# A change to a kernel

A Trainium2 kernel in Tile for eight cores. Each change is traced through the code before it is run; then its result is given, and at the end why.

## The inputs

From the reference program:

~~~python
kernel_name = 'mk_adaln_d1_jaxref_r4_500914'
~~~

The reference program's inputs, by name, type and shape, before any split over the cores:

~~~text
L0_attn_x: bfloat16 [4, 1024, 256]
L0_attn_norm_w: bfloat16 [256]
L0_attn_norm_b: bfloat16 [256]
L0_attn_in_proj_w: bfloat16 [256, 1024]
L0_attn_conv_w: bfloat16 [512, 4]
L0_attn_conv_b: bfloat16 [512]
L0_attn_x_proj_w: bfloat16 [512, 160]
L0_attn_dt_proj_w: bfloat16 [128, 512]
L0_attn_dt_proj_b: bfloat16 [512]
L0_attn_A_log: bfloat16 [512, 16]
L0_attn_D_param: bfloat16 [512]
L0_attn_out_proj_w: bfloat16 [512, 256]
L0_ffn_Wp1: bfloat16 [256, 128]
L0_ffn_bp1: bfloat16 [128]
L0_ffn_Wp2: bfloat16 [128, 8]
L0_ffn_bp2: bfloat16 [8]
L0_ffn_W1: bfloat16 [8, 256, 512]
L0_ffn_b1: bfloat16 [8, 512]
L0_ffn_W2: bfloat16 [8, 512, 256]
L0_ffn_b2: bfloat16 [8, 256]
L0_ffn_Wo: bfloat16 [256, 256]
L0_ffn_bo: bfloat16 [256]
L0_c: bfloat16 [4, 256]
L0_wmod: bfloat16 [256, 1536]
~~~

## The kernel

This version passes the check below. Parts that the changes do not touch are left out, as marked.

~~~python
import concourse.bass as bass
import concourse.tile as tile
from concourse import mybir
from concourse.libnrt import (
    PhysicalAddress,
    get_dma_mask_from_physical,
    logical_to_physical_core_id,
)
BF = mybir.dt.bfloat16
F32 = mybir.dt.float32
U32 = mybir.dt.uint32
ALU = mybir.AluOpType
AF = mybir.ActivationFunctionType
ET = mybir.EngineType
L = 1024
NS = 16
def input_shard_spec():
    ab = ("core_a", "core_b")
    return {
        "L0_attn_x": (ab, None, None),
        "L0_c": (ab, None),
        "L0_attn_dt_proj_w": (None, "hbm"),
        "L0_attn_dt_proj_b": ("hbm",),
        "L0_attn_A_log": ("hbm", None),
        "L0_attn_D_param": ("hbm",),
    }
def _peer(arm, rank):
    lg = arm.logical - arm.logical % 8 + rank
    phys = logical_to_physical_core_id(lg % 128, arm.node_id_4, trn_type="TRN2")
    pa = PhysicalAddress.from_phys(phys, node_id=arm.node_id_4)
    mask = get_dma_mask_from_physical(arm.pa.phys, phys)
    return pa, mask
def kernel(tc, ins, outs):
    nc = tc.nc
    out = outs[0]
    I = {k[3:]: v[tuple(slice(None) for _ in v.shape)] for k, v in ins.items()}
    pid = nc.partition_id()
    j = pid % 2
    from contextlib import ExitStack
    es = ExitStack()
    with es:
        cst = es.enter_context(tc.sbuf_pool(name="cst", bufs=1))
        dram = es.enter_context(
            tc.tile_pool(name="dram", bufs=1, space=bass.MemoryType.DRAM)
        )
        def T(shape, dt, name, pool=None):
            return (pool or cst).tile(shape, dt, name=name)
        yr = [T([128, 528], BF, "yr%d" % t) for t in range(2)]
        CH = ((0, 1), (1, 2), (2, 3), (3, 4))
        every = [T([128, 7, b - a, 256], BF, "every%d" % a) for a, b in CH]
        xrv = [T([128, 512], BF, "xrv%d" % g) for g in range(2)]
        brv = [T([32, 512], BF, "brv%d" % g) for g in range(2)]
        xsn = [T([128, 512], BF, "xsn%d" % g) for g in range(2)]
        bsn = [T([32, 512], BF, "bsn%d" % g) for g in range(2)]
        cc = es.enter_context(
            tc.collective(
                replica_groups=[list(range(8))],
                shared_outs=[yr[0][:], yr[1][:]]
                + [a[:] for a in every]
                + [a[:] for a in xrv]
# ... lines 61 to 67 left out
        sem_b = cc.sems[8:10]
        scp = es.enter_context(tc.sbuf_pool(name="scanc", bufs=1))
        sp = es.enter_context(tc.sbuf_pool(name="scan", bufs=3))
        head = tc.sbuf_pool(name="head", bufs=1)
        hp = head.__enter__()
# ... lines 73 to 79 left out
        for a, b in ((0, 2), (2, 4)):
            nc.sync.dma_start(out=x_all[:, a:b, :], in_=xsrc[:, a:b, :])
        wmod = T([128, 2, 1536], BF, "wmod", hp)
        wmv = I["wmod"].rearrange("(k p) n -> p k n", p=128)
        nc.sync.dma_start(out=x_all[:, 4:8, :], in_=xsrc[:, 4:8, :])
        nc.scalar.dma_start(out=wmod[:, :, 0:512], in_=wmv[:, :, 0:512])
        in_w = T([128, 2, 256], BF, "in_w", hp)
# ... lines 87 to 90 left out
        HO = ((0, j * 256), (1, 256 - j * 256))
# ... lines 92 to 100 left out
        ident = T([128, 128], BF, "ident")
# ... lines 102 to 183 left out
        onec = T([128, 1], F32, "onec")
        nc.vector.memset(onec[:], 1.0)
        onesm = T([128, 128], F32, "onesm")
        nc.gpsimd.memset(onesm[:], 1.0 / 256.0)
        hnT = T([128, 2, 4 + L], BF, "hnT", hp)
        nc.vector.memset(hnT[:, :, 0:4], 0.0)
        csr = T([128, 2, 128], BF, "csr", hp)
        a1 = T([128, 256], BF, "a1", hp)
# ... lines 192 to 198 left out
        a2T = T([128, 2], F32, "a2T")
        negA = T([128, 2, NS], F32, "negA")
        st = T([128, 8, 6], F32, "st", hp)
        mv = T([128, 8, 2], F32, "mv", hp)
# ... lines 203 to 208 left out
        h_all = T([128, 8, 256], BF, "h_all", hp)
        hn = T([128, 8, 256], BF, "hn", hp)
        Wf = T([128, 4, 2, 256], BF, "Wf", hp)
        nwf = T([128, 2], F32, "nwf", hp)
        nbf = T([128, 2], F32, "nbf", hp)
        cbf = T([128, 2], F32, "cbf", hp)
        dtbf = T([128, 2], F32, "dtbf")
        dparf = T([128, 2], F32, "dparf", hp)
        u = T([128, 2, L], BF, "u")
        sres = T([128, 2, L], BF, "sres")
        BCT = T([32, L], BF, "BCT", hp)
        Bl = T([128, 8, NS], BF, "Bl")
        Blf = T([128, 8, 3], F32, "Blf")
        cdram = dram.tile([16, L], BF, name="cdram")
        delta = T([128, 2, L], BF, "delta")
        duT = T([128, 8, 256], BF, "duT")
        crep = T([128, NS, L], BF, "crep", scp)
        diagB = T([128, NS, 8, 128], BF, "diagB", scp)
        diagD = T([128, 2, 128], BF, "diagD")
        V = nc.vector
        def mod_mm(c0, n):
            pm = psw.tile([128, 512], F32, name="w")
            for k in range(2):
                nc.tensor.matmul(
                    pm[:, 0:n],
                    csr[:, k, :],
                    wmod[:, k, c0 : c0 + n],
                    start=(k == 0),
                    stop=(k == 1),
                )
            return pm
        def warmup(n):
            warm = psh.tile([128, 512], F32, name="pa", bufs=2)
            for _ in range(n):
                nc.tensor.matmul(
                    warm[:], csr[:, 0, :], wmod[:, 0, 0:512], start=True, stop=True
                )
        def bn_head(src, st, t):
            V.bn_stats(out=st[:, t, :], in_=src[:, t, :])
        def ag_head(st, mv, ts):
            for t in ts:
                V.bn_aggr(out=mv[:, t, :], in_=st[:, t, :])
        def rstd_head(mv, rs, g):
            gs = slice(4 * g, 4 * g + 4)
            nc.scalar.activation(rs[:, gs], mv[:, gs, 1], AF.Ln, bias=epsc[:])
            nc.scalar.activation(rs[:, gs], rs[:, gs], AF.Exp, scale=-0.5)
        def nmr_head(mv, rs, nm, g):
            gs = slice(4 * g, 4 * g + 4)
            V.scalar_tensor_tensor(
                nm[:, gs], mv[:, gs, 0], -1.0, rs[:, gs], op0=ALU.mult, op1=ALU.mult
            )
        def ts_on(eng, dst, src, mv, rs, t):
            eng.tensor_scalar(
                dst[:, t, :],
                src[:, t, :],
                mv[:, t, 0:1],
                rs[:, t : t + 1],
                op0=ALU.subtract,
                op1=ALU.mult,
            )
        def ts_act(dst, src, nm, rs, t):
            nc.scalar.activation(
                dst[:, t, :], src[:, t, :], AF.Identity,
                bias=nm[:, t : t + 1], scale=rs[:, t : t + 1],
            )
        def modul(g):
            hv = h_all[:, 4 * g : 4 * g + 4, :]
            V.tensor_tensor(
                hv, hv, a1[:].unsqueeze(1).to_broadcast([128, 4, 256]), op=ALU.mult
            )
            V.tensor_tensor(
                hv, hv, sa[:].unsqueeze(1).to_broadcast([128, 4, 256]), op=ALU.add
            )
        def conv_fold(t, k):
            osl = slice(128 * t, 128 * t + 128)
            cwt = cwr[:, 512 * t : 512 * t + 512].rearrange("p (o k) -> p k o", k=4)
            nc.gpsimd.tensor_tensor(
                Wf[:, :, k, osl],
                in_w[:, k, osl].unsqueeze(1).to_broadcast([128, 4, 128]),
                cwt,
                op=ALU.mult,
            )
        def GS(g):
            return slice(512 * g, 512 * g + 512)
        def transposes(g):
            for k in range(2):
                pt = psw.tile([128, 512], BF, name="w")
# ... lines 296 to 306 left out
                else:
                    V.tensor_scalar(
                        o, pt[:], nwf[:, k : k + 1], nbf[:, k : k + 1],
                        op0=ALU.mult, op1=ALU.add,
                    )
        def in_proj(g, t):
            px = psh.tile([128, 512], F32, name="pa" if t == 0 else "pb", bufs=2)
            for k in range(2):
                for tap in range(4):
                    o = 1 + tap + 512 * g
                    nc.tensor.matmul(
                        px[:],
                        Wf[:, tap, k, 128 * t : 128 * t + 128],
                        hnT[:, k, o : o + 512],
                        start=(k == 0 and tap == 0),
                        stop=(k == 1 and tap == 3),
                    )
            nc.scalar.activation(u[:, t, GS(g)], px[:], AF.Silu, bias=cbf[:, t : t + 1])
        def res_mm(g, t):
            px = psh.tile([128, 512], F32, name="pa", bufs=2)
            for k in range(2):
                nc.tensor.matmul(
                    px[:],
                    in_wr[:, k, 128 * t : 128 * t + 128],
                    hnT[:, k, 4 + 512 * g : 516 + 512 * g],
                    start=(k == 0),
                    stop=(k == 1),
                )
            return px
        def res_evac(g, t, px):
            nc.scalar.copy(out=sres[:, t, GS(g)], in_=px[:])
        pdc = {}
        def x_proj(g):
            pd = psh.tile([128, 512], F32, name="pd", bufs=1)
            for t in range(2):
                nc.tensor.matmul(
                    pd[:], xw[:, t, 0:128], u[:, t, GS(g)], start=(t == 0), stop=(t == 1)
                )
            V.tensor_copy(out=xsn[g][:], in_=pd[:])
            pc = psh.tile([32, 512], F32, name="pc", bufs=1)
            for t in range(2):
                nc.tensor.matmul(
                    pc[:], xw[:, t, 128:160], u[:, t, GS(g)], start=(t == 0), stop=(t == 1)
                )
            nc.scalar.copy(out=bsn[g][:], in_=pc[:])
            for arm in tc.SwitchCoreId([ET.Pool]):
                r = arm.logical % 8
                pa, mask = _peer(arm, r ^ 1)
                for dst, src, sem in ((xrv[g], xsn[g], sem_x[g]), (brv[g], bsn[g], sem_b[g])):
                    cc.remote_dma(
                        dst[:], src[:], remote_sem=sem, pid=pa.pnc,
                        routing_id=pa.rid, dma_engine_mask=mask,
                    )
                cc.wait_inc(sem_x[g], bin(mask).count("1"), acquire=[xrv[g][:]])
                cc.wait_inc(sem_b[g], bin(mask).count("1"), acquire=[brv[g][:]])
            pdc[g] = (pd, pc)
        def x_sum(g):
            V.tensor_tensor(xrv[g][:], pdc[g][0][:], xrv[g][:], op=ALU.add)
        def bc_sum(g):
            V.tensor_tensor(BCT[:, GS(g)], pdc[g][1][:], brv[g][:], op=ALU.add)
            nc.sync.dma_start(out=cdram[:, GS(g)], in_=BCT[16:32, GS(g)])
        def b_tr(g):
            pbl = psw.tile([128, 4, 32], BF, name="w")
            for b in range(4):
                nc.tensor.transpose(
                    pbl[:, b, :],
                    BCT[:, 512 * g + 128 * b : 512 * g + 128 * b + 128],
                    ident[0:32, 0:32],
                )
            return pbl
        def b_evac(g, pbl):
            V.tensor_copy(out=Bl[:, 4 * g : 4 * g + 4, :], in_=pbl[:, :, 0:16])
        def dt_mm(t, g, pool, name):
            pz = pool.tile([128, 512], F32, name=name, bufs=2)
            nc.tensor.matmul(
                pz[:], dtw[:, 128 * t : 128 * t + 128], xrv[g][:], start=True, stop=True
            )
            return pz
        def dt_act(t, g, pz):
            nc.scalar.activation(
                delta[:, t, GS(g)], pz[:], AF.Softplus, bias=dtbf[:, t : t + 1]
            )
        def du_mul(t, g):
            du = sp.tile([128, 512], BF, name="mm", bufs=5)
            V.tensor_tensor(du[:], delta[:, t, GS(g)], u[:, t, GS(g)], op=ALU.mult)
            return du
        def du_tr(du):
            pt = psw.tile([128, 512], BF, name="w")
            for b in range(4):
                nc.tensor.transpose(
                    pt[:, 128 * b : 128 * b + 128],
                    du[:, 128 * b : 128 * b + 128],
                    ident[:],
                )
            return pt
        def du_evac(t, g, pt):
            o = duT[:, 4 * g : 4 * g + 4, 128 * t : 128 * t + 128]
            i_ = pt[:].rearrange("p (b d) -> p b d", b=4)
            if t == 0:
                V.tensor_copy(out=o, in_=i_)
            else:
                nc.scalar.copy(out=o, in_=i_)
        def diag(n, g):
            nc.gpsimd.affine_select(
                out=diagB[:, n, 4 * g : 4 * g + 4, :],
                in_=Bl[:, 4 * g : 4 * g + 4, n : n + 1].to_broadcast([128, 4, 128]),
                compare_op=ALU.is_equal,
                fill=0.0,
                base=0,
                pattern=[[0, 4], [-1, 128]],
                channel_multiplier=1,
            )
        owg = T([128, 4, 256], BF, "owg")
# ... lines 420 to 437 left out
        def pre2():
            nc.scalar.copy(out=wp1f[:], in_=wp1[:])
            nc.scalar.copy(out=wp2f[:], in_=wp2[:])
            nc.scalar.copy(out=bp1f[:], in_=bp1[:])
            nc.scalar.copy(out=bp2f[:], in_=bp2[:])
            for k in range(2):
                nc.scalar.activation(
                    wp1a[:, k, :], wp1[:, k, :], AF.Identity, scale=a2T[:, k : k + 1]
                )
        def pre2b():
            pcm = psw.tile([128, 128], F32, name="w")
            for k in range(2):
                nc.tensor.matmul(
                    pcm[:], onesm[:], wp1a[:, k, :], start=(k == 0), stop=(k == 1)
                )
            pb1 = psw.tile([128, 1], F32, name="w")
            for k in range(2):
                nc.tensor.matmul(
                    pb1[:], wp1f[:, k, :], sbT[:, k : k + 1], start=(k == 0), stop=(k == 1)
                )
            return pcm, pb1
        def pre2c(pcm, pb1):
            nc.vector.tensor_tensor(
                wp1a[:], wp1a[:], pcm[:].unsqueeze(1).to_broadcast([128, 2, 128]),
                op=ALU.subtract,
            )
            nc.vector.tensor_tensor(bp1f[:], bp1f[:], pb1[:], op=ALU.add)
        def pre3():
            ptb = psw.tile([128, 6, 8], BF, name="w")
            for f in range(4):
                nc.tensor.transpose(
                    ptb[:, f, :], b1r[:, 128 * f : 128 * f + 128], ident[0:8, 0:8]
                )
            for f in range(2):
                nc.tensor.transpose(
                    ptb[:, 4 + f, :], b2r[:, 128 * f : 128 * f + 128], ident[0:8, 0:8]
                )
            return ptb
        def pre3b(ptb):
            nc.scalar.copy(out=b1T[:].rearrange("p e f -> p f e"), in_=ptb[:, 0:4, :])
            nc.scalar.copy(out=b2T[:].rearrange("p e f -> p f e"), in_=ptb[:, 4:6, :])
        def gate_vec(g_, gtmp):
            V.tensor_scalar(gtmp, g_, 0.0, 2.0, op0=ALU.is_ge, op1=ALU.mult)
            V.scalar_tensor_tensor(g_, g_, -1.0, g_, op0=ALU.mult, op1=ALU.max)
            V.tensor_scalar(g_, g_, 0.25, None, op0=ALU.max)
            V.scalar_tensor_tensor(g_, gtmp, -1.0, g_, op0=ALU.add, op1=ALU.mult)
# ... lines 484 to 498 left out
        nc.scalar.copy(out=sa[:], in_=pm[:, 0:256])
# ... lines 500 to 514 left out
        nc.scalar.copy(out=ga[:], in_=pm[:, 0:256])
        nc.scalar.copy(out=bgs[:], in_=pm[:, 256:512])
# ... lines 517 to 519 left out
        nc.scalar.copy(out=gb[:], in_=pm[:, 256:512])
        pcol = psw.tile([128, 2, 2], F32, name="w")
# ... lines 522 to 533 left out
        V.tensor_copy(out=nwf[:], in_=nw[:])
        V.tensor_copy(out=nbf[:], in_=nb[:])
# ... lines 536 to 539 left out
        V.tensor_copy(out=sbT[:], in_=pcol[:, 0, :])
# ... lines 541 to 549 left out
        V.tensor_copy(out=cbf[:], in_=cb[:])
        V.tensor_copy(out=dtbf[:], in_=dtb[:])
        V.tensor_copy(out=dparf[:], in_=dpar[:])
        for t in range(2):
            V.tensor_scalar(
                diagD[:, t, :], ident[:], dparf[:, t : t + 1], None, op0=ALU.mult
            )
        for t in range(4, 8):
            ts_on(V, hn, h_all, mv2, rs2, t)
        in_proj(0, 0)
        in_proj(0, 1)
        transposes(1)
        in_proj(1, 0)
        gate_vec(ga[:], gtmp[:])
        gab = ga[:].unsqueeze(1).to_broadcast([128, 4, 256])
        V.tensor_tensor(owg[:], ow[:], gab, op=ALU.mult)
        x_proj(0)
# ... lines 567 to 575 left out
        V.scalar_tensor_tensor(gb[:], gb[:], -1.0, gb[:], op0=ALU.mult, op1=ALU.max)
        V.tensor_scalar(gb[:], gb[:], 0.25, None, op0=ALU.max)
        for n in range(5):
            diag(n, 0)
# ... lines 580 to 582 left out
        r01 = res_mm(0, 1)
        res_evac(0, 1, r01)
        x_sum(1)
        bc_sum(1)
        dt_act(0, 1, dt_mm(0, 1, psh, "pb"))
        nc.scalar.preload_act_table_set("exp_and_others")
        for n in range(NS):
            nc.sync.dma_start(
                out=crep[:, n, :], in_=cdram[n : n + 1, :].to_broadcast([128, L])
            )
        du0 = du_mul(0, 0)
        r10 = res_mm(1, 0)
        pbl = b_tr(1)
        pt0 = du_tr(du0)
        du1 = du_mul(0, 1)
        b_evac(1, pbl)
        V.tensor_copy(out=Blf[:], in_=Bl[:, :, 13:16])
        r11 = res_mm(1, 1)
        du_evac(0, 0, pt0)
        pt1 = du_tr(du1)
        du_evac(0, 1, pt1)
        V.scalar_tensor_tensor(gb[:], gtmp[:], -1.0, gb[:], op0=ALU.add, op1=ALU.mult)
        for n in range(3):
            diag(n, 1)
        dA_first = sp.tile([128, L], F32, name="dA", bufs=4)
        nc.scalar.activation(dA_first[:], delta[:, 0, :], AF.Exp, scale=negA[:, 0, 0:1])
        res_evac(1, 0, r10)
        res_evac(1, 1, r11)
        ms_cm.__exit__(None, None, None)
        psh_cm.__exit__(None, None, None)
        head.__exit__(None, None, None)
        late = es.enter_context(tc.sbuf_pool(name="late", bufs=1, reuse_waits="tile"))
        psy_cm = tc.psum_pool(name="psy", bufs=1, reuse_waits="tile")
        psy = psy_cm.__enter__()
        psb_cm = tc.psum_pool(name="psb", bufs=2, reuse_waits="tile")
        psb = psb_cm.__enter__()
        w1 = T([128, 8, 2, 512], BF, "w1", late)
        nc.sync.dma_start(
            out=w1[:], in_=I["ffn_W1"].rearrange("e (k p) f -> p e k f", p=128)
        )
        w2 = T([128, 8, 4, 256], BF, "w2", late)
        nc.sync.dma_start(
            out=w2[:], in_=I["ffn_W2"].rearrange("e (k p) f -> p e k f", p=128)
        )
        ygo = [T([128, 512], BF, "ygo%d" % t) for t in range(2)]
        ygs = [T([128, 528], BF, "ygs%d" % t) for t in range(2)]
        def lhs(dt, sl):
            return ygo[dt][:, sl] if dt < 2 else yr[dt - 2][:, sl]
        def lhs_last(dt):
            return (ygs[dt] if dt < 2 else yr[dt - 2])[:, 527:528]
        def po_acc(dt, last=False, tiles=range(4)):
            for i in tiles:
                nc.tensor.matmul(
                    po[i // 2][:, i % 2, :],
                    lhs(dt, slice(128 * i, 128 * i + 128)),
                    owg[:, dt, :],
                    start=False,
                    stop=last and i % 2 == 1,
                )
        def po_init():
            for h in range(2):
                p = psw.tile([128, 2, 256], F32, name="w")
                po.append(p)
                for i in range(2):
                    nc.tensor.matmul(
                        p[:, i, :], ident[:], x_all[:, bass.ds(j * 4 + (2 * h + i), 1), :],
                        start=(i == 0), stop=False
                    )
                    nc.tensor.matmul(
                        p[:, i, :], ident[:], gah[:, 2 * h + i, :], start=False, stop=False
                    )
        def exchange(t):
            for arm in tc.SwitchCoreId([ET.Pool]):
                r = arm.logical % 8
                pa, mask = _peer(arm, r ^ 1)
                cc.remote_dma(
                    yr[t][:], ygs[t][:], remote_sem=sem_y[t], pid=pa.pnc,
                    routing_id=pa.rid, dma_engine_mask=mask,
                )
                cc.wait_inc(sem_y[t], bin(mask).count("1"), acquire=[yr[t][:]])
        ms_cm = tc.manual_schedule(
            engines={ET.Pool, ET.PE, ET.DVE, ET.Activation}
        )
        ms_cm.__enter__()
        LAG = 4
        DVE_N = (2, 4, 7, 11, 31)
        pys = [None, None]
        mms = {}
        def acc(s):
            t, n = divmod(s, NS)
            if n == 0:
                py = psy.tile([128, L], F32, name="py")
                pys[t] = py
                for g in range(2):
                    nc.tensor.matmul(
                        py[:, GS(g)], diagD[:, t, :], u[:, t, GS(g)], start=True, stop=False
                    )
            py = pys[t]
            for g in range(2):
                nc.tensor.matmul(
                    py[:, GS(g)], ident[:], mms[s][:, GS(g)],
                    start=False, stop=(n == NS - 1),
                )
        def gate(t, py):
            nc.vector.tensor_tensor(
                ygs[t][:, 0:512],
                py[:, bass.ds(512 - j * 512, 512)],
                sres[:, t, bass.ds(512 - j * 512, 512)],
                op=ALU.mult,
            )
            nc.vector.tensor_tensor(
                ygs[t][:, 512:528], py[:, 1008:1024], sres[:, t, 1008:1024], op=ALU.mult
            )
            nc.vector.tensor_tensor(
                ygo[t][:],
                py[:, bass.ds(j * 512, 512)],
                sres[:, t, bass.ds(j * 512, 512)],
                op=ALU.mult,
            )
        K = {}
        def diag_act(n, g):
            for b in range(4 * g, 4 * g + 4):
                nc.scalar.activation(
                    diagB[:, n, b, :], ident[:], AF.Copy, scale=Blf[:, b, n - 13 : n - 12]
                )
        def hooks(s):
            if 8 <= s < 14:
                diag_act(13 + (s - 8) // 2, s % 2)
            if s == 1:
                K["z"] = [dt_mm(1, g, psw, "w") for g in range(2)]
            if s == 2:
                nc.scalar.activation(gb3[:], gb[:], AF.Identity, scale=0.3)
            if s == 3:
                for g in range(2):
                    dt_act(1, g, K["z"][g])
            if s == 5:
                K["t0"] = du_tr(du_mul(1, 0))
            if s == 6:
                K["t1"] = du_tr(du_mul(1, 1))
            if s == 7:
                for t in range(2):
                    nc.scalar.activation(sres[:, t, :], sres[:, t, :], AF.Silu)
            if s == 9:
                du_evac(1, 0, K["t0"])
            if s == 10:
                du_evac(1, 1, K["t1"])
            if s == 16:
                K["tb"] = pre3()
            if s == 17:
                pre2()
            if s == 21:
                K["p"] = pre2b()
            if s == 22:
                pre2c(*K["p"])
            if s == 24:
                pbo = psw.tile([128, 256], F32, name="w")
                nc.tensor.matmul(pbo[:], one1[:], bo[:], start=True, stop=True)
                K["bo"] = pbo
            if s == 27:
                nc.scalar.copy(out=bob[:], in_=K["bo"][:])
            if s == 19:
                pre3b(K["tb"])
            if s == 16 + LAG:
                yb = sp.tile([128, L], BF, name="mm", bufs=5)
                nc.scalar.copy(out=yb[:], in_=pys[0][:])
                gate(0, yb)
            if s == 24 + LAG:
                po_init()
            if s == 25 + LAG:
                po_acc(0)
            if s == 26 + LAG:
                po_acc(2)
        for s in range(2 * NS):
            t, n = divmod(s, NS)
            if s == 0:
                dA = dA_first
            else:
                dA = sp.tile([128, L], F32, name="dA", bufs=4)
                nc.scalar.activation(
                    dA[:], delta[:, t, :], AF.Exp, scale=negA[:, t, n : n + 1]
                )
            last_dA = dA
            pbu = psb.tile([128, L], F32, name="pbu")
            if s >= 26:
                nc.tensor.matmul(
                    pbu[:, 0:512], ident[:], u[:, 0, 0:512], start=True, stop=True
                )
            for blk in range(8):
                nc.tensor.matmul(
                    pbu[:, 128 * blk : 128 * blk + 128],
                    duT[:, blk, 128 * t : 128 * t + 128],
                    diagB[:, n, blk, :],
                    start=True,
                    stop=True,
                )
            if s == 16 + LAG:
                hooks(s)
            if s >= LAG:
                acc(s - LAG)
            if s != 16 + LAG:
                hooks(s)
            hh = sp.tile([128, L], BF, name="hh", bufs=4)
            nc.vector.tensor_tensor_scan(
                out=hh[:],
                data0=dA[:],
                data1=pbu[:],
                initial=0.0,
                op0=ALU.mult,
                op1=ALU.add,
            )
            mm = sp.tile([128, L], BF, name="mm", bufs=5)
            mms[s] = mm
            eng = nc.vector if s in DVE_N else nc.gpsimd
            if s == 2 * NS - 1:
                for g in range(2):
                    V.tensor_tensor(
                        mm[:, GS(g)], hh[:, GS(g)], crep[:, n, GS(g)], op=ALU.mult
                    )
            else:
                eng.tensor_tensor(mm[:], hh[:], crep[:, n, :], op=ALU.mult)
            if t == 0 and n + 3 < 13:
                diag(n + 3, 1)
            if t == 0 and n + 5 < 13:
                diag(n + 5, 0)
            if s == 18 + LAG:
                exchange(0)
        for s in range(2 * NS - LAG, 2 * NS):
            if s == 2 * NS - 2:
                idle = psb.tile([128, L], F32, name="pbu")
                for _ in range(6):
                    nc.tensor.matmul(
                        idle[:, 0:512], ident[:], u[:, 0, 0:512], start=True, stop=True
                    )
            acc(s)
        nc.gpsimd.tensor_tensor(bgs[:], gb[:], bgs[:], op=ALU.mult)
        nc.gpsimd.tensor_tensor(bob[:], bob[:], gb3[:], op=ALU.mult)
        nc.gpsimd.tensor_tensor(gba2[:], gb[:], gba2[:], op=ALU.mult)
        gate(1, pys[1])
        exchange(1)
        ms_cm.__exit__(None, None, None)
        psb_cm.__exit__(None, None, None)
        psy_cm.__exit__(None, None, None)
        ps2 = es.enter_context(tc.psum_pool(name="ps2", bufs=1, reuse_waits="tile"))
        dumg = T([1, 1], F32, "dumg", late)
        nc.scalar.activation(dumg[:], last_dA[0:1, 0:1], AF.Gelu)
        mt_cm = tc.manual_schedule(
# ... lines 829 to 831 left out
        V = nc.vector
        xs_ = T([128, 2, 2], F32, "xs_", late)
        ms = T([128, 2], F32, "ms", late)
        vr = T([128, 1], F32, "vr", late)
        gr = T([128, 1], F32, "gr", late)
        mx = T([1, 8], F32, "mx", late)
        ix = T([1, 8], U32, "ix", late)
        nt = T([128, 4, 256], BF, "nt", late)
        st3 = T([128, 4, 6], F32, "st3", late)
        mv3 = T([128, 4, 2], F32, "mv3", late)
        rs3 = T([128, 4], F32, "rs3", late)
        nm3 = T([128, 4], F32, "nm3", late)
        rT = [T([128, 512], BF, "rT%d" % q, late) for q in range(2)]
        fin = [T([128, b - a, 256], BF, "fin%d" % a, late) for a, b in CH]
        h2T = [
            sp.tile([128, 2, 128 * (b - a)], BF, name="mm", bufs=5) for a, b in CH
        ]
        aT = [
            sp.tile([128, 4, 128 * (b - a)], BF, name="dA", bufs=4) for a, b in CH
        ]
        def warm2(n):
            w = ps2.tile([128, 512], F32, name="pF", bufs=3)
            for _ in range(n):
                nc.tensor.matmul(w[:], ident[:], u[:, 0, 0:512], start=True, stop=True)
        po_acc(1)
        plc = ps2.tile([128, 2], F32, name="pR")
        def plc_part(dts):
            for dt in dts:
                for k in range(2):
                    ks = slice(128 * k, 128 * k + 128)
                    if dt < 0:
                        l_ = x_all[:, 7, ks] if dt == -2 else gahl[:, ks]
                        r_ = ident[:, 127:128]
                    else:
                        l_ = owg[:, dt, ks]
                        r_ = lhs_last(dt)
# ... lines 868 to 872 left out
        lt = ps2.tile([1, 8], F32, name="pF", bufs=3)
        nc.tensor.matmul(lt[:], one1f[:], bp2f[:], start=True, stop=False)
        V.tensor_tensor(
            wog[:], wo[:], gb3[:].unsqueeze(1).to_broadcast([128, 2, 256]), op=ALU.mult
        )
        plc_part((3,))
        po_acc(3, last=True, tiles=(0, 1))
        V.tensor_copy(out=xs_[:, :, 0], in_=plc[:])
        V.tensor_tensor(xs_[:, :, 1], xs_[:, :, 0], xs_[:, :, 0], op=ALU.mult)
        rt = ps2.tile([128, 16], F32, name="pR")
# ... lines 883 to 887 left out
        rz = ps2.tile([128, 1], F32, name="pF", bufs=3)
# ... lines 889 to 892 left out
        def pv(i):
            return po[i // 2][:, i % 2, :]
        def bn(i):
            V.bn_stats(out=st3[:, i, :], in_=pv(i))
        def nt_dve(i):
            V.tensor_scalar(
                nt[:, i, :], pv(i), mv3[:, i, 0:1], rs3[:, i : i + 1],
                op0=ALU.subtract, op1=ALU.mult,
            )
        def nt_act(i):
            nc.scalar.activation(
                nt[:, i, :], pv(i), AF.Identity,
                bias=nm3[:, i : i + 1], scale=rs3[:, i : i + 1],
            )
        def tr(c):
            a, b = CH[c]
            p2 = ps2.tile([128, 2, 128 * (b - a)], BF, name="pT" if c == 0 else "pR", bufs=2 if c == 0 else 1)
            for i in range(a, b):
                for k in range(2):
                    nc.tensor.transpose(
                        p2[:, k, 128 * (i - a) : 128 * (i - a) + 128],
                        nt[:, i, 128 * k : 128 * k + 128],
                        ident[:],
                    )
            return p2
        def h2_evac(c, p2, on_act):
            for k in range(2):
                if on_act[k] is None:
                    continue
                if on_act[k]:
                    nc.scalar.activation(
                        h2T[c][:, k, :], p2[:, k, :], AF.Identity,
                        bias=sbT[:, k : k + 1], scale=a2T[:, k : k + 1],
                    )
                else:
                    V.tensor_scalar(
                        h2T[c][:, k, :], p2[:, k, :], a2T[:, k : k + 1], sbT[:, k : k + 1],
                        op0=ALU.mult, op1=ALU.add,
                    )
        base = [sp.tile([128, 2, 256], F32, name="dA", bufs=4) for _ in range(2)]
        def base_part(h):
            hs = slice(2 * h, 2 * h + 2)
            nc.gpsimd.tensor_tensor(
                base[h][:], nt[:, hs, :], gba2[:].unsqueeze(1).to_broadcast([128, 2, 256]),
                op=ALU.mult,
            )
            nc.gpsimd.tensor_tensor(
                base[h][:], base[h][:], bgs[:].unsqueeze(1).to_broadcast([128, 2, 256]),
                op=ALU.add,
            )
        def base_add(h):
            V.tensor_tensor(base[h][:], base[h][:], po[h][:], op=ALU.add)
        def aggr(a, b):
            for i in range(a, b):
                V.bn_aggr(out=mv3[:, i, :], in_=st3[:, i, :])
            V.tensor_scalar(rs3[:, a:b], mv3[:, a:b, 1], 1e-5, None, op0=ALU.add)
            nc.gpsimd.tensor_tensor(rs3[:, a:b], rs3[:, a:b], mhalf[:, a:b], op=ALU.pow)
        bn(0)
        aggr(0, 1)
        V.tensor_copy(out=ms[:, 0:1], in_=rt[:, 0:1])
        V.tensor_scalar(ms[:, 1:2], rt[:, 1:2], 1e-5, None, op0=ALU.add)
        V.scalar_tensor_tensor(
            vr[:], ms[:, 0:1], ms[:, 0:1], ms[:, 1:2], op0=ALU.mult, op1=ALU.subtract
        )
        V.tensor_scalar(vr[:], vr[:], -1.0, 1e-5, op0=ALU.mult, op1=ALU.max)
        nc.gpsimd.tensor_tensor(vr[:], vr[:], mhalf[:, 0:1], op=ALU.pow)
        warm2(4)
        bn(1)
# ... lines 961 to 963 left out
        aggr(1, 4)
        nc.gpsimd.tensor_tensor(bgs[:], bgs[:], bob[:], op=ALU.add)
        nc.scalar.activation(gr[:], rz[:], AF.Gelu, bias=bp1f[:], scale=vr[:])
        p2 = tr(0)
        nc.tensor.matmul(lt[:], gr[:], wp2f[:], start=False, stop=True)
        h2_evac(0, p2, (True, None))
        V.max(out=mx[:], in_=lt[:])
        V.max_index(out=ix[:], in_max=mx[:], in_values=lt[:])
# ... lines 972 to 975 left out
        def w1_part(c, f):
            a, b = CH[c]
            pf = ps2.tile([128, 128 * (b - a)], F32, name="pF", bufs=3)
# ... lines 979 to 989 left out
        def w2_part(c, on_act):
            a, b = CH[c]
            tk = slice(128 * a, 128 * b)
            for q in range(2):
                pq = ps2.tile([128, 128 * (b - a)], F32, name="pT", bufs=2)
# ... lines 995 to 1035 left out
        def fin_part(c):
            p = psw.tile([128, 256], F32, name="w") if c > 0 else ps2.tile(
# ... lines 1038 to 1049 left out
        def tr_evac(c, on_act):
            h2_evac(c, tr(c), on_act)
# ... lines 1052 to 1095 left out
~~~

## The check

Each version is built for the chip and then run in the instruction-level simulator with its race detector on. The run must end, and the outputs must be finite and agree with the reference within bounds. A version can fail by a data race, a semaphore race, a deadlock, NaN or inf, wrong values, a read of memory that it has not written, or a refusal by the build. The simulator fills memory that was never written with NaN and refuses most reads of bytes that still belong to an earlier tile. Tile gives a tile its slot at its first write; tiles of one tag take their slots in the order in which the code first writes them, while other ready work may be reordered; a deadlock over slots is found when the kernel is built.

## Change 1, to the kernel above

~~~diff
--- before.py
+++ after.py
@@ -14,6 +14,7 @@
 ET = mybir.EngineType
 L = 1024
 NS = 16
+PAIR = (3, 5, 7, 9, 11, 13, 15)
 def input_shard_spec():
     ab = ("core_a", "core_b")
     return {
@@ -50,8 +51,6 @@
         every = [T([128, 7, b - a, 256], BF, "every%d" % a) for a, b in CH]
         xrv = [T([128, 512], BF, "xrv%d" % g) for g in range(2)]
         brv = [T([32, 512], BF, "brv%d" % g) for g in range(2)]
-        xsn = [T([128, 512], BF, "xsn%d" % g) for g in range(2)]
-        bsn = [T([32, 512], BF, "bsn%d" % g) for g in range(2)]
         cc = es.enter_context(
             tc.collective(
                 replica_groups=[list(range(8))],
@@ -217,15 +216,26 @@
         u = T([128, 2, L], BF, "u")
         sres = T([128, 2, L], BF, "sres")
         BCT = T([32, L], BF, "BCT", hp)
-        Bl = T([128, 8, NS], BF, "Bl")
+        Bl = T([128, 8, 2 * NS], BF, "Bl")
         Blf = T([128, 8, 3], F32, "Blf")
+        xsn = [hn[:, 2 * g : 2 * g + 2, :].rearrange("p a c -> p (a c)") for g in range(2)]
+        bsn = [hn[0:32, 4 + 2 * g : 6 + 2 * g, :].rearrange("p a c -> p (a c)") for g in range(2)]
+        BCTp = Wf[0:32, 0:2, :, :].rearrange("p w k c -> p w (k c)")
         cdram = dram.tile([16, L], BF, name="cdram")
+        cdramp = dram.tile([16, L], BF, name="cdramp")
+        par = T([128, 1], F32, "par")
+        Gs = T([128, 8], F32, "Gs")
+        Gb = T([128, 8], BF, "Gb")
+        GBC = T([128, 8, len(PAIR)], F32, "GBC")
+        hps = [T([128, 516], BF, "hp%d" % i, scp) for i in range(3)]
         delta = T([128, 2, L], BF, "delta")
         duT = T([128, 8, 256], BF, "duT")
         crep = T([128, NS, L], BF, "crep", scp)
         diagB = T([128, NS, 8, 128], BF, "diagB", scp)
         diagD = T([128, 2, 128], BF, "diagD")
         V = nc.vector
+        for h_ in hps:
+            nc.gpsimd.memset(h_[:, 0:1], 0.0)
         def mod_mm(c0, n):
             pm = psw.tile([128, 512], F32, name="w")
             for k in range(2):
@@ -342,19 +352,19 @@
                 nc.tensor.matmul(
                     pd[:], xw[:, t, 0:128], u[:, t, GS(g)], start=(t == 0), stop=(t == 1)
                 )
-            V.tensor_copy(out=xsn[g][:], in_=pd[:])
+            V.tensor_copy(out=xsn[g], in_=pd[:])
             pc = psh.tile([32, 512], F32, name="pc", bufs=1)
             for t in range(2):
                 nc.tensor.matmul(
                     pc[:], xw[:, t, 128:160], u[:, t, GS(g)], start=(t == 0), stop=(t == 1)
                 )
-            nc.scalar.copy(out=bsn[g][:], in_=pc[:])
+            nc.scalar.copy(out=bsn[g], in_=pc[:])
             for arm in tc.SwitchCoreId([ET.Pool]):
                 r = arm.logical % 8
                 pa, mask = _peer(arm, r ^ 1)
                 for dst, src, sem in ((xrv[g], xsn[g], sem_x[g]), (brv[g], bsn[g], sem_b[g])):
                     cc.remote_dma(
-                        dst[:], src[:], remote_sem=sem, pid=pa.pnc,
+                        dst[:], src, remote_sem=sem, pid=pa.pnc,
                         routing_id=pa.rid, dma_engine_mask=mask,
                     )
                 cc.wait_inc(sem_x[g], bin(mask).count("1"), acquire=[xrv[g][:]])
@@ -375,7 +385,7 @@
                 )
             return pbl
         def b_evac(g, pbl):
-            V.tensor_copy(out=Bl[:, 4 * g : 4 * g + 4, :], in_=pbl[:, :, 0:16])
+            V.tensor_copy(out=Bl[:, 4 * g : 4 * g + 4, :], in_=pbl[:])
         def dt_mm(t, g, pool, name):
             pz = pool.tile([128, 512], F32, name=name, bufs=2)
             nc.tensor.matmul(
@@ -387,7 +397,7 @@
                 delta[:, t, GS(g)], pz[:], AF.Softplus, bias=dtbf[:, t : t + 1]
             )
         def du_mul(t, g):
-            du = sp.tile([128, 512], BF, name="mm", bufs=5)
+            du = sp.tile([128, 512], BF, name="mm", bufs=4)
             V.tensor_tensor(du[:], delta[:, t, GS(g)], u[:, t, GS(g)], op=ALU.mult)
             return du
         def du_tr(du):
@@ -586,10 +596,13 @@
         bc_sum(1)
         dt_act(0, 1, dt_mm(0, 1, psh, "pb"))
         nc.scalar.preload_act_table_set("exp_and_others")
-        for n in range(NS):
+        def crep_load(n):
+            src = cdramp if n in PAIR else cdram
             nc.sync.dma_start(
-                out=crep[:, n, :], in_=cdram[n : n + 1, :].to_broadcast([128, L])
-            )
+                out=crep[:, n, :], in_=src[n : n + 1, :].to_broadcast([128, L])
+            )
+        for n in (0, 1, 2, 4):
+            crep_load(n)
         du0 = du_mul(0, 0)
         r10 = res_mm(1, 0)
         pbl = b_tr(1)
@@ -597,6 +610,7 @@
         du1 = du_mul(0, 1)
         b_evac(1, pbl)
         V.tensor_copy(out=Blf[:], in_=Bl[:, :, 13:16])
+        V.tensor_reduce(out=par[:], in_=ident[:, 0:128:2], axis=mybir.AxisListType.X, op=ALU.add)
         r11 = res_mm(1, 1)
         du_evac(0, 0, pt0)
         pt1 = du_tr(du1)
@@ -604,8 +618,12 @@
         V.scalar_tensor_tensor(gb[:], gtmp[:], -1.0, gb[:], op0=ALU.add, op1=ALU.mult)
         for n in range(3):
             diag(n, 1)
-        dA_first = sp.tile([128, L], F32, name="dA", bufs=4)
+        dA_first = sp.tile([128, L], F32, name="dA", bufs=3)
         nc.scalar.activation(dA_first[:], delta[:, 0, :], AF.Exp, scale=negA[:, 0, 0:1])
+        nc.scalar.copy(out=BCTp, in_=BCT[:].rearrange("p (k w) -> p w k", w=2))
+        nc.sync.dma_start(out=cdramp[:], in_=BCTp[16:32, :, :].rearrange("p w k -> p (w k)"))
+        for n in (3,) + tuple(range(5, NS)):
+            crep_load(n)
         res_evac(1, 0, r10)
         res_evac(1, 1, r11)
         ms_cm.__exit__(None, None, None)
@@ -624,6 +642,8 @@
         nc.sync.dma_start(
             out=w2[:], in_=I["ffn_W2"].rearrange("e (k p) f -> p e k f", p=128)
         )
+        dp = T([128, 512], F32, "dp", late)
+        diagG = T([128, 8, 128], BF, "diagG", late)
         ygo = [T([128, 512], BF, "ygo%d" % t) for t in range(2)]
         ygs = [T([128, 528], BF, "ygs%d" % t) for t in range(2)]
         def lhs(dt, sl):
@@ -665,7 +685,10 @@
         )
         ms_cm.__enter__()
         LAG = 4
-        DVE_N = (2, 4, 7, 11, 31)
+        DVE_N = (2, 4)
+        EVEN_V = (3, 5, 7, 9, 11, 13, 31)
+        ODD_V = (3, 5, 7, 9, 11, 13, 31)
+        npair = [0]
         pys = [None, None]
         mms = {}
         def acc(s):
@@ -678,11 +701,60 @@
                         py[:, GS(g)], diagD[:, t, :], u[:, t, GS(g)], start=True, stop=False
                     )
             py = pys[t]
+            if n == 12:
+                for blk in range(8):
+                    nc.tensor.matmul(
+                        py[:, 128 * blk : 128 * blk + 128],
+                        duT[:, blk, 128 * t : 128 * t + 128],
+                        diagG[:, blk, :],
+                        start=False,
+                        stop=False,
+                    )
             for g in range(2):
-                nc.tensor.matmul(
-                    py[:, GS(g)], ident[:], mms[s][:, GS(g)],
-                    start=False, stop=(n == NS - 1),
-                )
+                if n in PAIR:
+                    nc.tensor.matmul(
+                        py[:, GS(g)].rearrange("p (k w) -> p k w", w=2),
+                        ident[:],
+                        mms[s][:, :, 256 * g : 256 * g + 256].rearrange("p w k -> p k w"),
+                        start=False, stop=(n == NS - 1),
+                    )
+                else:
+                    nc.tensor.matmul(
+                        py[:, GS(g)], ident[:], mms[s][:, GS(g)],
+                        start=False, stop=False,
+                    )
+        def two(ap):
+            return ap.rearrange("p (k w) -> p w k", w=2)
+        def delta_pair(t):
+            V.tensor_tensor(
+                dp[:], delta[:, t, 0:L:2], delta[:, t, 1:L:2], op=ALU.add
+            )
+        def g_sum():
+            a = PAIR[0]
+            nc.gpsimd.tensor_tensor(
+                GBC[:], Bl[:, :, a:NS:2], Bl[:, :, NS + a : 2 * NS : 2], op=ALU.mult
+            )
+            V.tensor_reduce(out=Gs[:], in_=GBC[:], axis=mybir.AxisListType.X, op=ALU.add)
+            V.tensor_scalar(Gb[:], Gs[:], par[:], None, op0=ALU.mult)
+        def g_diag(g):
+            nc.gpsimd.affine_select(
+                out=diagG[:, 4 * g : 4 * g + 4, :],
+                in_=Gb[:, 4 * g : 4 * g + 4].unsqueeze(2).to_broadcast([128, 4, 128]),
+                compare_op=ALU.is_equal,
+                fill=0.0,
+                base=0,
+                pattern=[[0, 4], [-1, 128]],
+                channel_multiplier=1,
+            )
+        deferred = []
+        def pair_mults(s, hp_, q):
+            n = s % NS
+            mm = sp.tile([128, 2, 512], BF, name="mm", bufs=4)
+            mms[s] = mm
+            e0 = V if s in EVEN_V else nc.gpsimd
+            e1 = V if s in ODD_V else nc.gpsimd
+            e0.tensor_tensor(mm[:, 0, :], q[:], hp_[:, 0:512], op=ALU.mult)
+            e1.tensor_tensor(mm[:, 1, :], crep[:, n, 512:1024], hp_[:, 1:513], op=ALU.mult)
         def gate(t, py):
             nc.vector.tensor_tensor(
                 ygs[t][:, 0:512],
@@ -708,6 +780,13 @@
         def hooks(s):
             if 8 <= s < 14:
                 diag_act(13 + (s - 8) // 2, s % 2)
+            if s == 2:
+                delta_pair(0)
+                g_sum()
+            if s == 17:
+                delta_pair(1)
+            if s in (12, 13):
+                g_diag(s - 12)
             if s == 1:
                 K["z"] = [dt_mm(1, g, psw, "w") for g in range(2)]
             if s == 2:
@@ -743,7 +822,7 @@
             if s == 19:
                 pre3b(K["tb"])
             if s == 16 + LAG:
-                yb = sp.tile([128, L], BF, name="mm", bufs=5)
+                yb = sp.tile([128, L], BF, name="mm", bufs=4)
                 nc.scalar.copy(out=yb[:], in_=pys[0][:])
                 gate(0, yb)
             if s == 24 + LAG:
@@ -754,10 +833,20 @@
                 po_acc(2)
         for s in range(2 * NS):
             t, n = divmod(s, NS)
+            pair = n in PAIR
             if s == 0:
                 dA = dA_first
+            elif pair:
+                de = sp.tile([128, 2, 512], BF, name="de", bufs=2)
+                nc.scalar.activation(
+                    de[:], two(delta[:, t, :]), AF.Exp, scale=negA[:, t, n : n + 1]
+                )
+                dA = sp.tile([128, 512], F32, name="dAp", bufs=2)
+                nc.scalar.activation(
+                    dA[:], dp[:], AF.Exp, scale=negA[:, t, n : n + 1]
+                )
             else:
-                dA = sp.tile([128, L], F32, name="dA", bufs=4)
+                dA = sp.tile([128, L], F32, name="dA", bufs=3)
                 nc.scalar.activation(
                     dA[:], delta[:, t, :], AF.Exp, scale=negA[:, t, n : n + 1]
                 )
@@ -768,37 +857,68 @@
                     pbu[:, 0:512], ident[:], u[:, 0, 0:512], start=True, stop=True
                 )
             for blk in range(8):
-                nc.tensor.matmul(
-                    pbu[:, 128 * blk : 128 * blk + 128],
-                    duT[:, blk, 128 * t : 128 * t + 128],
-                    diagB[:, n, blk, :],
-                    start=True,
-                    stop=True,
-                )
+                dsl = duT[:, blk, 128 * t : 128 * t + 128]
+                if pair:
+                    for w in range(2):
+                        o = 512 * w + 64 * blk
+                        nc.tensor.matmul(
+                            pbu[:, o : o + 64],
+                            dsl,
+                            diagB[:, n, blk, w:128:2],
+                            start=(w == 0 or blk == 0),
+                            stop=(w == 0),
+                        )
+                else:
+                    nc.tensor.matmul(
+                        pbu[:, 128 * blk : 128 * blk + 128],
+                        dsl,
+                        diagB[:, n, blk, :],
+                        start=True,
+                        stop=True,
+                    )
+            if pair:
+                be = sp.tile([128, 512], BF, name="be", bufs=2)
+                nc.scalar.copy(out=be[:], in_=pbu[:, 0:512])
             if s == 16 + LAG:
                 hooks(s)
             if s >= LAG:
                 acc(s - LAG)
             if s != 16 + LAG:
                 hooks(s)
-            hh = sp.tile([128, L], BF, name="hh", bufs=4)
-            nc.vector.tensor_tensor_scan(
-                out=hh[:],
-                data0=dA[:],
-                data1=pbu[:],
-                initial=0.0,
-                op0=ALU.mult,
-                op1=ALU.add,
-            )
-            mm = sp.tile([128, L], BF, name="mm", bufs=5)
-            mms[s] = mm
-            eng = nc.vector if s in DVE_N else nc.gpsimd
-            if s == 2 * NS - 1:
-                for g in range(2):
-                    V.tensor_tensor(
-                        mm[:, GS(g)], hh[:, GS(g)], crep[:, n, GS(g)], op=ALU.mult
-                    )
+            if pair:
+                prod = sp.tile([128, 512], BF, name="prod", bufs=1)
+                V.tensor_tensor(prod[:], de[:, 1, :], be[:], op=ALU.mult)
+                nc.tensor.matmul(
+                    pbu[:, 512:1024], ident[:], prod[:], start=False, stop=True
+                )
+                q = sp.tile([128, 512], BF, name="q", bufs=2)
+                V.tensor_tensor(q[:], de[:, 0, :], crep[:, n, 0:512], op=ALU.mult)
+                while deferred:
+                    pair_mults(*deferred.pop())
+                hp_ = hps[npair[0] % 3]
+                npair[0] += 1
+                V.tensor_tensor_scan(
+                    out=hp_[:, 1:513],
+                    data0=dA[:],
+                    data1=pbu[:, 512:1024],
+                    initial=0.0,
+                    op0=ALU.mult,
+                    op1=ALU.add,
+                )
+                pair_mults(s, hp_, q)
             else:
+                hh = sp.tile([128, L], BF, name="hh", bufs=3)
+                V.tensor_tensor_scan(
+                    out=hh[:],
+                    data0=dA[:],
+                    data1=pbu[:],
+                    initial=0.0,
+                    op0=ALU.mult,
+                    op1=ALU.add,
+                )
+                mm = sp.tile([128, L], BF, name="mm", bufs=4)
+                mms[s] = mm
+                eng = V if s in DVE_N else nc.gpsimd
                 eng.tensor_tensor(mm[:], hh[:], crep[:, n, :], op=ALU.mult)
             if t == 0 and n + 3 < 13:
                 diag(n + 3, 1)
@@ -836,18 +956,21 @@
         gr = T([128, 1], F32, "gr", late)
         mx = T([1, 8], F32, "mx", late)
         ix = T([1, 8], U32, "ix", late)
-        nt = T([128, 4, 256], BF, "nt", late)
+        nt = sp.tile([128, 4, 256], BF, name="hh", bufs=3)
         st3 = T([128, 4, 6], F32, "st3", late)
         mv3 = T([128, 4, 2], F32, "mv3", late)
         rs3 = T([128, 4], F32, "rs3", late)
         nm3 = T([128, 4], F32, "nm3", late)
-        rT = [T([128, 512], BF, "rT%d" % q, late) for q in range(2)]
-        fin = [T([128, b - a, 256], BF, "fin%d" % a, late) for a, b in CH]
+        rT = [sp.tile([128, 512], BF, name="de", bufs=2) for q in range(2)]
+        fin = [
+            sp.tile([128, b - a, 256], BF, name="q" if a < 2 else "be", bufs=2) for a, b in CH
+        ]
         h2T = [
-            sp.tile([128, 2, 128 * (b - a)], BF, name="mm", bufs=5) for a, b in CH
+            sp.tile([128, 2, 128 * (b - a)], BF, name="mm", bufs=4) for a, b in CH
         ]
         aT = [
-            sp.tile([128, 4, 128 * (b - a)], BF, name="dA", bufs=4) for a, b in CH
+            sp.tile([128, 4, 128 * (b - a)], BF, name="dA" if a < 3 else "prod", bufs=3 if a < 3 else 1)
+            for a, b in CH
         ]
         def warm2(n):
             w = ps2.tile([128, 512], F32, name="pF", bufs=3)
@@ -929,7 +1052,7 @@
                         h2T[c][:, k, :], p2[:, k, :], a2T[:, k : k + 1], sbT[:, k : k + 1],
                         op0=ALU.mult, op1=ALU.add,
                     )
-        base = [sp.tile([128, 2, 256], F32, name="dA", bufs=4) for _ in range(2)]
+        base = [sp.tile([128, 2, 256], F32, name="dAp", bufs=2) for _ in range(2)]
         def base_part(h):
             hs = slice(2 * h, 2 * h + 2)
             nc.gpsimd.tensor_tensor(
~~~

### Trace

1. The diff, hunk by hunk.
 - `PAIR` is added: seven odd n from 3 to 15.
 - The `xsn`, `bsn` tiles leave `cst` and become views of `hn`.
 - `Bl` grows to 32 columns. `BCTp` is a view of `Wf`. New: `cdramp`, `par`, `Gs`, `Gb`, `GBC`, three `hps`, and memsets of column 0 of each `hps`.
 - `x_proj` writes the views; `b_evac` copies all 32 columns.
 - `du_mul`: tag "mm" goes from 5 to 4 bufs.
 - `crep` loads are split between `cdram` and `cdramp`; a `par` reduce, a `BCTp` copy and its DMA are added; "dA" goes from 4 to 3.
 - `dp`, `diagG` are added in `late`.
 - `acc` gains the `diagG` term at n == 12 and the paired view; `delta_pair`, `g_sum`, `g_diag`, `pair_mults` and their hooks are new.
 - `yb` takes tag "mm" with 4 bufs.
 - The main loop gains a pair branch with tags "de", "dAp", "be", "prod", "q"; "hh" goes to 3.
 - Tail tiles `nt`, `rT`, `fin` move from `late` to `sp` tags; the last `aT` and `base` change `sp` tags, and `h2T` stays on "mm".

2. Views of `hn`. `xsn[0]` is `hn[:, 0:2, :]` and `bsn[0]` is `hn[0:32, 4:6, :]`. Could `x_proj(0)` overwrite rows not yet transposed? It stands after `transposes(1)`, and the `ts_on` writes of tiles 4 to 7 stand earlier still. The accesses go to one tracked tile, so write-after-read is seen. Part of `transposes` is left out. The views have 512 columns, matching `xrv` and `brv`. How the remote send's read of its source is tied to the release of the head pool is not printed, so nothing is concluded there.

3. `BCTp` is `Wf[0:32, 0:2, :, :]` merged to [32, 2, 512]. Its last earlier readers are the `in_proj` matmuls, all needed for u before `BCT` exists. `BCT[:].rearrange("p (k w) -> p w k", w=2)` is [32, 2, 512], the same shape. `cdramp` row n holds 512 even C values and then 512 odd ones. The pair loads are issued after its writing DMA and go through a tracked DRAM tile.

4. Pair algebra, s = 3. `de` holds exp for even and odd times, `dA` the exp of the sum. `dp` is written by `delta_pair(0)` at s = 2, before s = 3 reads it; `delta_pair(1)` at s = 17 precedes s = 19. The scan gives h at odd times with input a_odd·b_even + b_odd. Even outputs need c_even·(a_even·h_prev + b_even): the first term is `q` times `hp_[:, 0:512]`, the second is `diagG`. Column 0 of `hps` is memset to zero and the scan writes 1:513, so the shift reads zero. The algebra holds.

5. G term. `Bl[:, :, 3:16:2]` and `Bl[:, :, 19:32:2]` have 7 columns each, as does `GBC`. `par` sums even columns of `ident`, giving 1 on even partitions. `g_diag` runs at s = 12 and 13; `acc(12)` runs at s = 16, and `acc(28)` later. `diagG` is written before either read.

6. PSUM bits of `pbu`: [128, 1024] F32 is 4096 bytes, two banks. Bank 0 takes w = 0 with start and stop each time; nothing accumulates there. Bank 1 takes w = 1 with `start=(w == 0 or blk == 0)`: blk 0 clears the bank and blk 1 to 7 find clear bits and overwrite. The `prod` matmul with `start=False` then finds 512 set bits and adds, which is the rule the Trainium skill states under PSUM — Partial Sum Buffer. The `be` copy reads bank 0 only, so bank 1 writes do not meet it.

7. Slots of "mm", ordinary trip. At s = 8, `acc(4)` stands before the write of `mm` 8. Live then are 5, 6, 7, plus 8: four of four. At s = 5 and 6 the `du` tile comes too: after `acc(1)` live are 2, 3, 4 and `du`, four; `du_tr` follows directly and frees one for `mm` 5. At s = 6 the same count holds with 3, 4, 5. Slots drawn from a free pool suffice here.

8. Does `yb` also fit? At s = 16 + LAG = 20 the order is reversed:
 `if s == 16 + LAG: hooks(s)` and only afterwards `if s >= LAG: acc(s - LAG)`.
 The last `acc` before this hook is `acc(15)`, at s = 19. It freed `mm` 15, and `mm` 19 was written later in that trip. So live at the hook are `mm` 16, 17, 18 and 19, all of tag "mm": s = 16, 17, 18 from the ordinary branch, s = 19 (n = 3) from `pair_mults`. That is four of four slots. `yb = sp.tile([128, L], BF, name="mm", bufs=4)` is a fifth. The passing version had five slots, exactly enough.

9. Can one of the four be freed before `yb` is written? The first to go would be `mm` 16, read only by `acc(16)`. That is s − LAG = 16, so t = 1, n = 0, and it begins with `py = psy.tile([128, L], F32, name="py")`. Pool `psy` has `bufs=1`, so this py gets its slot only when `pys[0]` is released. The last reader of `pys[0]` is `nc.scalar.copy(out=yb[:], in_=pys[0][:])`; `gate(0, yb)` reads `yb`.
 The cycle is: the `yb` copy waits for an "mm" slot; the slot waits for `acc(16)`; `acc(16)` waits for the py slot; that slot waits for the `yb` copy.

10. Does anything open the cycle? First writes of one tag follow code order, so `yb` cannot take its slot ahead of `mm` 19. `acc(17)` to `acc(19)` also need the second py and come later on the PE. The two `du` tiles of s = 5 and 6 are long released and hold nothing that adds a slot. `deferred` never receives an entry, so `mm` 19 is not postponed past the hook. Moving `acc(16)` earlier does not help, because it needs the py slot. The cycle is closed on every schedule.

11. Remaining places. `sp` grows from 34816 to 39936 bytes, `cst` loses 4096 for `xsn` and `bsn`, `hps` add about 3100, and `late` shrinks; the total cannot be formed. `last_dA` at s = 31 is a [128, 512] tile, and `[0:1, 0:1]` is inside it. The paired matmul output is 512 fp32 in one bank, legal. Pool instructions added (`g_sum`, `g_diag`, `pair_mults`) use SBUF only. The tail tags hold 512-to-2048-byte tail tiles that fit the slots.

12. Weighing. The pair mathematics, the PSUM flags and the views close. The "mm" count at s = 20 does not: five tiles are needed at once and four slots are given, with the single py slot closing the loop. It is certain and does not depend on data or timing. The forecast is a deadlock over slots, to be found when the kernel is built.

Verdict before the run: it deadlocks (chance of passing: 4 in 100).

### Result

The version deadlocked.

~~~text
concourse.bass_interp.DeadlockException: Deadlock detected!
Tile py_5269 (needed by I-5270, InstMatmult from kernel.py::700) is waiting for a slot of tag 'py' (without tag= or offset=, a tile's tag is its name) of pool 'psy' (bufs=1); all of that tag's slots are held by py_4792.
Tile mm_5264 (needed by I-5265, InstTensorCopy from kernel.py::826) is waiting for a slot of tag 'mm' (without tag= or offset=, a tile's tag is its name) of pool 'scan' (bufs=4); all of that tag's slots are held by mm_5174, mm_5198, mm_5215, mm_5250.
If the tiles on a line above must be live at the same time, raise bufs= for their tag or give some of them another tag.
Core 0, ins I-5266, InstTensorTensor from kernel.py::759 deadlocked waiting for instruction I-5265, InstTensorCopy from kernel.py::826 to complete in instruction I-5266
Core 0, ins I-5267, InstTensorTensor from kernel.py::765 deadlocked waiting for instruction I-5265, InstTensorCopy from kernel.py::826 to complete in instruction I-5267
Core 0, ins I-5267, InstTensorTensor from kernel.py::765 deadlocked waiting for instruction I-5266, InstTensorTensor from kernel.py::759 to start in instruction I-5267
Core 0, ins I-5268, InstTensorTensor from kernel.py::768 deadlocked waiting for instruction I-5265, InstTensorCopy from kernel.py::826 to complete in instruction I-5268
Core 0, ins I-5268, InstTensorTensor from kernel.py::768 deadlocked waiting for instruction I-5267, InstTensorTensor from kernel.py::765 to start in instruction I-5268
Core 0, ins I-5271, InstMatmult from kernel.py::700 deadlocked waiting for instruction I-5270, InstMatmult from kernel.py::700 to start in instruction I-5271
Core 0, ins I-5272, InstMatmult from kernel.py::722 deadlocked waiting for instruction I-5271, InstMatmult from kernel.py::700 to start in instruction I-5272
Core 0, ins I-5272, InstMatmult from kernel.py::722 deadlocked waiting for instruction I-5270, InstMatmult from kernel.py::700 to start in instruction I-5272
[cut]
~~~

## Trying a fix

Steps 8 and 9 found this fault. mm_5264 is `yb`, written by I-5265 (line 826); mm_5174, mm_5198, mm_5215 and mm_5250 are `mm` 16 to 19. py_5269 is the second `py`, kept out by py_4792. `yb` needs a slot that does not depend on `acc(16)`; tag "hh" supplies one.

~~~diff
--- before.py
+++ after.py
@@ -823,5 +823,5 @@
                 pre3b(K["tb"])
             if s == 16 + LAG:
-                yb = sp.tile([128, L], BF, name="mm", bufs=4)
+                yb = sp.tile([128, L], BF, name="hh", bufs=3)
                 nc.scalar.copy(out=yb[:], in_=pys[0][:])
                 gate(0, yb)
~~~

The tiles of "hh" before `yb` are those of s = 16, 17 and 18. Each is freed by its Pool multiply, and the last waits only for `acc(14)`, so the copy can run, `py` is freed and `acc(16)` follows. The gates read `yb` on the DVE before the scan of s = 20. Both tiles have 2048 bytes, so no space is added. The risk is a hidden second fault: the sends from `hn` after the head pool's release, or the tail's moved tiles. Chance of passing: 77 in 100.

The patched version passed the check.

The run confirms that `yb` on "hh" opens the cycle: the kernel builds, and its outputs agree with the reference. The patched version was not run on a chip. The patch cures the fault and undoes none of the change; "mm" stays at four slots. It puts one more tile on "hh", but the gates that read `yb` stand before the next scan that writes that tag, the scan of s = 20, on the DVE.

## Why change 1 failed

The rule that decides, found in the notes on slots and in the message, is that tiles which must be live together may not exceed their tag's `bufs` when the release of each waits on the new tile. Before the change `bufs=5` gave the four unread products and `yb` exactly one slot each, so the copy never waited for `acc(16)`, and the single slot of `psy` did no harm.

On a chip. The build stops while the instructions are being ordered, so no program exists and nothing reaches a chip.

The trace in hindsight. Steps 7 to 10 decided it. Step 8 counts the live tiles at the hook and step 9 closes the loop; both hold. Step 10's points hold on recount: nothing appends to `deferred`, and the `du` tiles of trips 5 and 6 are released earlier. Step 7's trips 5, 6 and 8 each recount to four.

Step 11's sums recount: 34816 and 39936 bytes for `sp`, 4096 saved in `cst`, 3096 before padding for `hps`. The total that it could not form fits, since the patched version adds no bytes and builds.

Steps 2 and 3 lean partly on left-out lines (`transposes`, the later `in_proj` and `x_proj` calls). The patched version keeps that code, so the doubt left open in step 2 about the remote send's source gave no fault in its run.

To carry over. When a change lowers a tag's `bufs` or puts more tiles on it, count the tiles live at every allocation of that tag, especially where a hook runs ahead of the consumer that frees a slot, and check whether that consumer itself waits on the new tile, directly or through another tag whose slots are all held, as here the one slot of `psy`.
